# Masked cross-attention residual followed by a quantised gated feed-forward layer

A Trainium2 kernel in raw Bass, and a series of changes to it. Each change is traced through the code, then its result is given.

The kernel walks over batches of four token tiles: `batches` unrolls the first batch and the last two and loops over the rest with `Fori`. The sync engine loads inputs and weights and stores results, and TensorE does transposes and matmuls into PSUM. ScalarE does exponentials, Silu, tanh and PSUM copies, VectorE does statistics, gating, maxima and residuals, and GpSimd computes scale factors and rounds activations. Most slots overlap one tile's feed-forward work with later tiles' normalisation or the next batch's attention. All buffers are allocated by hand, and counting semaphores raised by the producers and awaited by the consumers carry the order between instructions that share a buffer.

## The inputs

The reference program's inputs, by name, type and shape:

~~~text
x: float32 [8, 512, 512]
ctx_2048: float32 [8, 64, 512]
mask_BxS2_bk0: bool [8, 64]
L0_ffn_w1: float32 [2048, 512]
L0_ffn_g1: float32 [512]
L0_ffn_w2: float32 [2048, 512]
L0_ffn_g2: float32 [512]
L0_ffn_w3: float32 [512, 2048]
L0_ffn_g3: float32 [2048]
~~~

## The kernel

This version passes the check below. Parts that the changes do not touch are left out, as marked.

~~~python
from contextlib import ExitStack
import concourse.bass as bass
from concourse import mybir
ALU = mybir.AluOpType
ACT = mybir.ActivationFunctionType
AX_X = mybir.AxisListType.X
F32 = mybir.dt.float32
BF16 = mybir.dt.bfloat16
I16 = mybir.dt.int16
U8 = mybir.dt.uint8
P = 128
NEG = 1e30
LN_EPS = 1e-5
RMS_EPS = 1e-8
ACT_MAX_FLOOR = 1e-4
QMAX = 127.0
MAGIC = 1.5 * 2.0 ** 23
CODE = 0x4000
def bit_ffn_xattn(nc, x, xT, ctx_rows, mask, maskT, w1T, w2T, w3T, g1, g2, g3, out):
    B, S, D = x.shape
    M = ctx_rows.shape[1]
    H = g3.shape[0]
    KD = D // P
    KH = H // P
    TPB = S // P
    NT = B * TPB
    NCH = 4
    CH = H // NCH
    HB = 8
    HALF = HB * P
    NHALF = H // HALF
    WC = 4
    WN = D * H // P // WC
    SPLIT = B // 2
    assert CH == 512 and KD * 2 == HB and TPB == 4 and 2 * M == P and D == 512
    with ExitStack() as ctx:
        def sb(name, shape, dt=F32):
            return ctx.enter_context(nc.sbuf_tensor(name, shape, dt))
        def ps(name, shape, dt=F32):
            return ctx.enter_context(nc.psum_tensor(name, shape, dt))
        def sem(name):
            return ctx.enter_context(nc.semaphore(name))
        X = sb("X", [P, NT * D])
# ... lines 44 to 104 left out
        NZ = 4
# ... lines 106 to 125 left out
        T = ps("T", [P, HB, P], BF16)
        DN = ps("DN", [P, D])
        R = [ps(f"R{i}", [P, D]) for i in range(2)]
# ... lines 129 to 220 left out
        def xtile(t):
            return X[:, bass.ds(t * D, D)]
        def lowhalf(v):
            return v.bitcast(BF16).rearrange("p (n two) -> p n two", two=2)[:, :, 0]
# ... lines 225 to 228 left out
        def batches(eng, slot):
            def four(b, **kw):
                for j in range(TPB):
                    slot(b, j, **kw)
            four(0, first=True, attn=True, prep=True)
            with eng.Fori(1, B - 2) as b:
                four(b, attn=True, prep=True)
            four(B - 2, attn=True)
            four(B - 1, last=True)
        def later(t, n=1):
            return not (isinstance(t, int) and t < n)
        @block.sync
        def _(sp):
            def load_ctxc(a):
                if later(a):
                    sp.wait_ge(s_cc_made, a)
                sp.dma_start(ctxc[:, :], ctx_rows[a]).then_inc(s_ctxc_in, 16)
            def load_ctxr(a):
                if later(a):
                    sp.wait_ge(s_ro_ps, 2 * a)
                for h in range(2):
                    sp.dma_start(ctxr[h * M:(h + 1) * M, :], ctx_rows[a]).then_inc(s_ctxr_in, 16)
            def load_xT(a):
                if later(a):
                    sp.wait_ge(s_scores_ps, a)
                sp.dma_start(xTs[:, :, :, :].rearrange("p k j q -> p (k j q)"), xT[a]).then_inc(s_xT_in, 16)
            def load_x(a):
                if later(a):
                    sp.wait_ge(s_x_in, a * 16)
                dst = X[:, bass.ds(a * (TPB * D), TPB * D)]
                sp.dma_start(dst, x[a].rearrange("(p j) d -> p (j d)", p=P)).then_inc(s_x_in, 16)
            def load_w(dst, w, k, landed):
                sp.dma_start(dst[:, k * WN:(k + 1) * WN], w[:, k * WN:(k + 1) * WN]).then_inc(landed, 16)
            def store(b, j, t):
                sp.wait_ge(s_x2_made, t + 1)
                dst = out[b].rearrange("(p j) d -> p j d", p=P)[:, j, :]
                sp.dma_start(dst, xtile(t)).then_inc(s_stored, 16)
            load_ctxc(0)
            load_xT(0)
            sp.dma_start(mask8[:, :], mask.partition_broadcast(P)).then_inc(s_mask_in, 16)
            sp.dma_start(mask8T[:, :], maskT).then_inc(s_mask_in, 16)
            load_x(0)
            for k in range(WC):
                load_w(stageA, w1T, k, w_in[0][k])
            load_ctxr(0)
            for k in range(WC):
                load_w(stageB[:, :], w2T, k, w_in[1][k])
            for i, g in enumerate((g1, g2)):
                sp.dma_start(g12b[:, i, :], g.partition_broadcast(P)).then_inc(s_gains_in, 16)
            load_ctxc(1)
            load_xT(1)
            load_x(1)
            sp.dma_start(g3b[:, :], g3.partition_broadcast(P)).then_inc(s_gain3_in, 16)
            load_ctxr(1)
            for k in range(WC):
                sp.wait_ge(s_w1_q, k + 1)
                load_w(stageA, w3T, k, w_in[2][k])
                if k < SPLIT - 2:
                    load_x(k + 2)
            sp.wait_ge(s_w3_q, WC)
            for a in range(SPLIT, B):
                load_x(a)
            def slot(b, j, first=False, last=False, attn=False, prep=False):
                if not (first and j < 2):
                    if j < 2:
                        store(b - 1, j + TPB - 2, b * TPB + j - 2)
                    else:
                        store(b, j - 2, b * TPB + j - 2)
                if prep and j == 0:
                    load_ctxc(b + 2)
                if prep and j == 1:
                    load_xT(b + 2)
                if prep and j == 3:
                    load_ctxr(b + 2)
            batches(sp, slot)
            for j in range(TPB - 2, TPB):
                store(B - 1, j, NT - TPB + j)
            sp.wait_ge(s_stored, 16 * NT)
        @block.gpsimd
        def _(pool):
# ... lines 309 to 315 left out
            pool.wait_ge(s_const_mhalf, 1)
            def attention(a):
                pool.wait_ge(s_x_mv, a + 1)
                pool.nop(nofuse=True)
                nc.gpsimd.tensor_scalar(xve[:, :], xmv[:, :, 1], 1.0, LN_EPS, ALU.mult, ALU.add).then_inc(s_x_ve, 1)
                pool.wait_ge(s_x_ve, a + 1)
                if later(a):
                    pool.wait_ge(s_prob_made, TPB * a)
                nc.gpsimd.tensor_tensor(xrs[:, :], xve[:, :], mhalf[:, :], ALU.pow).then_inc(s_x_rs, 1)
                pool.wait_ge(s_x_rs, a + 1)
                pool.nop(nofuse=True)
                nc.gpsimd.tensor_scalar(rs[:, :], xrs[:, :], float(D) ** -0.5, 0.0, ALU.mult, ALU.add).then_inc(s_rs_made, 1)
            def stage_a_mean(t, j):
                pool.wait_ge(s_x1_made, t + 1)
                if later(t):
                    pool.wait_ge(s_a_ga, 2 * t)
                pool.nop(nofuse=True)
                nc.gpsimd.tensor_scalar(anm[:, :], x1sum[:, j:j + 1], -1.0 / D, 0.0, ALU.mult, ALU.add).then_inc(s_a_nm, 1)
            def stage_a_root(t):
                pool.wait_ge(s_a_vs, t + 1)
                pool.nop(nofuse=True)
                nc.gpsimd.tensor_scalar(avk[:, :], avs[:, :], (1.0 + RMS_EPS) / D, RMS_EPS * LN_EPS,
                                        ALU.mult, ALU.add).then_inc(s_a_vk, 1)
                pool.wait_ge(s_a_vk, t + 1)
                if later(t):
                    pool.wait_ge(s_a_f, t)
                nc.gpsimd.tensor_tensor(ak[:, :], avk[:, :], mhalf[:, 0:1], ALU.pow).then_inc(s_a_k, 1)
            def stage_a_worth(t, z):
                pool.wait_ge(s_a_max, t + 1)
                if later(t, NZ):
                    pool.wait_ge(s_silu_made, NCH * (t - NZ + 1))
                nc.gpsimd.tensor_tensor(asc[z][:, :], aa[z % 2][:, :], wc[:, 0:2], ALU.mult).then_inc(s_a_sc, 1)
                pool.wait_ge(s_a_sc, t + 1)
                pool.nop(nofuse=True)
                nc.gpsimd.tensor_scalar(asq[z][:, :], asc[z][:, 1:2], asc[z][:, 1:2], 1.0 / H, ALU.mult, ALU.mult)\
                    .then_inc(s_a_sq, 1)
            def round_12(t):
                pool.wait_ge(s_a_f, t + 1)
                if later(t):
                    pool.wait_ge(s_t12_ps, t)
                pool.nop(nofuse=True)
                for i in range(2):
                    nc.gpsimd.tensor_scalar(v12[:, i, :], ga[:, i, :], af[:, i:i + 1], MAGIC + CODE,
                                            ALU.mult, ALU.add).then_inc(s_v12_made, 1)
            def gain_3(t, n):
                pool.wait_ge(s_hp_made, NCH * t + n + 1)
                if later(t):
                    pool.wait_ge(s_v3_made, NHALF * (t - 1) + n * NHALF // NCH + 1)
                part = slice(n * CH, (n + 1) * CH)
                nc.gpsimd.tensor_tensor(gh[:, part], hp[:, part], g3b[:, part], ALU.mult).then_inc(s_gh_made, 1)
            def stage_h_root(t, z):
                pool.wait_ge(s_sq_made, NHALF * (t + 1))
                nc.gpsimd.tensor_tensor(hs1[:, :], hss[:, 0:1], hss[:, 1:2], ALU.add).then_inc(s_h_sum, 1)
                pool.wait_ge(s_h_sum, t + 1)
                pool.nop(nofuse=True)
                nc.gpsimd.tensor_scalar(hve[:, :], hs1[:, :], asq[z][:, :], RMS_EPS, ALU.mult, ALU.add).then_inc(s_h_ve, 1)
                pool.wait_ge(s_h_ve, t + 1)
                nc.gpsimd.tensor_tensor(hk[:, :], hve[:, :], mhalf[:, 0:1], ALU.pow).then_inc(s_h_k, 1)
            def round_3(t):
                pool.wait_ge(s_h_f, t + 1)
                for h in range(NHALF):
                    if later(t):
                        pool.wait_ge(s_t3_ps, NHALF * (t - 1) + h + 1)
                    pool.nop(nofuse=True)
                    nc.gpsimd.tensor_scalar(v3[:, h * HALF:(h + 1) * HALF], gh[:, h * HALF:(h + 1) * HALF],
                                            hf[:, :], MAGIC + CODE, ALU.mult, ALU.add).then_inc(s_v3_made, 1)
            steps = [0]
            def step(ins):
                steps[0] += 1
                ins.then_inc(s_coef_step, 1)
                pool.wait_ge(s_coef_step, steps[0])
            def arctanh_series(i):
                cols = slice(i, i + 1)
                sv, r, sq = ws[:, cols], ser[:, cols], sqr[:, cols]
                pool.wait_ge(s_w_mean, i + 1)
                nc.gpsimd.tensor_scalar(arg[:, 0, cols], sv, 1.0, 1.0, ALU.mult, ALU.add).then_inc(s_coef_arg, 1)
                nc.gpsimd.tensor_scalar(arg[:, 1, cols], sv, -1.0, 1.0, ALU.mult, ALU.add).then_inc(s_coef_arg, 1)
                step(nc.gpsimd.tensor_tensor(sq, sv, sv, ALU.mult))
                step(nc.gpsimd.tensor_scalar(r, sq, 1.0 / 17, 1.0 / 15, ALU.mult, ALU.add))
                for k in range(13, 0, -2):
                    step(nc.gpsimd.tensor_scalar(r, r, sq, 1.0 / k, ALU.mult, ALU.add))
                step(nc.gpsimd.tensor_scalar(low[:, cols], sv, 0.25, 1.0, ALU.is_lt, ALU.mult))
                step(nc.gpsimd.tensor_scalar(r, r, sv, low[:, cols], ALU.mult, ALU.mult))
                step(nc.gpsimd.tensor_scalar(high[:, cols], low[:, cols], -0.5, 0.5, ALU.mult, ALU.add))
            def arctanh_choice(c0, c1, n):
                cols = slice(c0, c1)
                r = ser[:, cols]
                pool.wait_ge(s_coef_ln, n)
                step(nc.gpsimd.tensor_tensor(lns[:, 0, cols], lns[:, 0, cols], lns[:, 1, cols], ALU.subtract))
                step(nc.gpsimd.tensor_tensor(high[:, cols], high[:, cols], lns[:, 0, cols], ALU.mult))
                step(nc.gpsimd.tensor_tensor(r, r, high[:, cols], ALU.add))
                nc.gpsimd.tensor_scalar(wc[:, cols], r, 1.0 / QMAX, 0.0, ALU.mult, ALU.add).then_inc(s_coef_ready, 1)
                pool.wait_ge(s_coef_ready, n)
            attention(0)
            arctanh_series(0)
            stage_a_mean(0, 0)
            stage_a_root(0)
            round_12(0)
            stage_a_mean(1, 1)
            stage_a_root(1)
            arctanh_series(1)
            arctanh_choice(0, 2, 1)
            stage_a_worth(0, 0)
            pool.wait_ge(s_gain3_in, 16)
            def slot(b, j, first=False, last=False, attn=False, prep=False):
                t = b * TPB + j
                ahead = not (last and j >= TPB - 2)
                if first and j == 0:
                    pool.wait_ge(s_w2_q, WC)
                gain_3(t, 0)
                gain_3(t, 1)
                if not (last and j == TPB - 1):
                    round_12(t + 1)
                    stage_a_worth(t + 1, (j + 1) % NZ)
                if ahead:
                    stage_a_mean(t + 2, (j + 2) % TPB)
                if attn and j == 0:
                    attention(b + 1)
                gain_3(t, 2)
                gain_3(t, 3)
                stage_h_root(t, j % NZ)
                if ahead:
                    stage_a_root(t + 2)
                round_3(t)
                if first and j == 1:
                    arctanh_series(2)
                    arctanh_choice(2, 3, 2)
            batches(pool, slot)
        @block.scalar
        def _(act):
            def attention_ccT(a):
                act.wait_ge(s_ccT_ps, a + 1)
                if later(a):
                    act.wait_ge(s_scores_ps, a)
                nc.scalar.copy(ccT[:, :, :].rearrange("p k m -> p (k m)"), R[0][:, 0:KD * M]).then_inc(s_ccT_made, 1)
            def attention_exp(a):
                act.wait_ge(s_rs_made, a + 1)
                act.wait_ge(s_sd_made, a + 1)
                if later(a):
                    act.wait_ge(s_probT_ps, a)
                for j in range(TPB):
                    nc.scalar.activation(prob[:, j, :], sd[:, j, :], ACT.Exp, scale=rs[:, j:j + 1],
                                         accum_out=psum_p[:, j:j + 1]).then_inc(s_prob_made, 1)
            def attention_probT(a):
                act.wait_ge(s_probT_ps, a + 1)
                nc.scalar.copy(probT[:, :, :].rearrange("p i q -> p (i q)"), R[0][:, 0:TPB // 2 * P])\
                    .then_inc(s_probT_made, 1)
            def stage_a_var(t):
                act.wait_ge(s_a_nm, t + 1)
                if later(t):
                    act.wait_ge(s_a_vk, t)
                nc.scalar.activation(junk_a[:, :], xtile(t), ACT.Square, bias=anm[:, :], accum_out=avs[:, :])\
                    .then_inc(s_a_vs, 1)
            def evac_12(t, q):
                act.wait_ge(s_t12_ps, t + 1)
                nc.scalar.activation(q12T[q][:, :, :].rearrange("p k q -> p (k q)"), Tint.rearrange("p k q -> p (k q)"),
                                     ACT.Copy, bias=-float(CODE)).then_inc(s_q12_made, 1)
            def evac_3(t, h):
                act.wait_ge(s_t3_ps, NHALF * t + h + 1)
                if later(t):
                    act.wait_ge(s_down_ps, t)
                nc.scalar.activation(q3T[:, h * HB:(h + 1) * HB, :].rearrange("p k q -> p (k q)"),
                                     Tint.rearrange("p k q -> p (k q)"), ACT.Copy, bias=-float(CODE)).then_inc(s_q3_made, 1)
            def silu(t, n, z):
                act.wait_ge(s_up1_ps, NCH * t + n + 1)
                if n == 0:
                    act.wait_ge(s_a_sc, t + 1)
                if later(t) or n >= 2:
                    act.wait_ge(s_hp_made, NCH * t + n - 1)
                nc.scalar.activation(sg[n % 2][:, :], S1[n % 2][:, :], ACT.Silu, scale=asc[z][:, 0:1])\
                    .then_inc(s_silu_made, 1)
            def square(t, h):
                act.wait_ge(s_hp_made, NCH * t + (h + 1) * NCH // NHALF)
                if later(t):
                    act.wait_ge(s_h_sum, t)
                nc.scalar.activation(junk[:, h * HALF:(h + 1) * HALF], hp[:, h * HALF:(h + 1) * HALF], ACT.Square,
                                     accum_out=hss[:, h:h + 1]).then_inc(s_sq_made, 1)
            def weight_abs(i, src, k, done):
                act.wait_ge(w_in[i][k], 16)
                unused = (W1f, W2f, W3f)[i]
                nc.scalar.activation(unused[:, k * WN:(k + 1) * WN], src[:, k * WN:(k + 1) * WN], ACT.Abs,
                                     accum_out=wabs[:, i, k:k + 1]).then_inc(done, 1)
            def weight_tanh(i, src, k, done):
                act.wait_ge(s_w_inv, i + 1)
                chunk = src[:, k * WN:(k + 1) * WN]
                nc.scalar.activation(chunk, chunk, ACT.Tanh, scale=winv[:, i:i + 1]).then_inc(done, 1)
            def logs(c0, c1, n):
                act.wait_ge(s_coef_arg, 2 * c1)
                nc.scalar.activation(lns[:, :, c0:c1], arg[:, :, c0:c1], ACT.Ln).then_inc(s_coef_ln, 1)
            attention_ccT(0)
            weight_abs(0, stageA, 0, s_w1_abs)
            weight_abs(0, stageA, 1, s_w1_abs)
            attention_exp(0)
            weight_abs(0, stageA, 2, s_w1_abs)
            attention_probT(0)
            weight_tanh(0, stageA, 0, s_w1_tanh)
            weight_tanh(0, stageA, 1, s_w1_tanh)
            stage_a_var(0)
            weight_tanh(0, stageA, 2, s_w1_tanh)
            weight_tanh(0, stageA, 3, s_w1_tanh)
            for k in range(2, WC):
                weight_abs(1, stageB[:, :], k, s_w2_abs)
            stage_a_var(1)
            weight_tanh(1, stageB[:, :], 0, s_w2_tanh)
            evac_12(0, 0)
            weight_tanh(1, stageB[:, :], 1, s_w2_tanh)
            logs(0, 2, 1)
            def slot(b, j, first=False, last=False, attn=False, prep=False):
                t = b * TPB + j
                old = not (first and j == 0)
                for n in range(NCH):
                    silu(t, n, j % NZ)
                    if n < 2 and first and j == 0:
                        weight_tanh(1, stageB[:, :], n + 2, s_w2_tanh)
                    if n == 0 and attn and j == 0:
                        attention_ccT(b + 1)
                    if n == 1 and attn and j == 1:
                        attention_probT(b + 1)
                    if n >= 1 and first and j == 1:
                        weight_tanh(2, stageA, n - 1, s_w3_tanh)
                    if n in (1, 2) and old:
                        if n == 2:
                            square(t, 0)
                        evac_3(t - 1, n - 1)
                if not old:
                    square(t, 0)
                if not (last and j == TPB - 1):
                    evac_12(t + 1, (j + 1) % 2)
                square(t, 1)
                if first and j == 1:
                    weight_tanh(2, stageA, WC - 1, s_w3_tanh)
                if not (last and j >= TPB - 2):
                    stage_a_var(t + 2)
                if attn and j == 0:
                    attention_exp(b + 1)
                if first and j == 0:
                    for k in range(2, WC):
                        weight_abs(2, stageA, k, s_w3_abs)
                if first and j == 1:
                    logs(2, 3, 2)
            batches(act, slot)
            for h in range(NHALF):
                evac_3(NT - 1, h)
        @block.vector
        def _(dve):
            def attention_cc(a):
                dve.wait_ge(s_ctxc_in, 16 * (a + 1))
                nc.vector.bn_stats(cstat[:, :], ctxc[:, :]).then_inc(s_cc_stat, 1)
                dve.wait_ge(s_cc_stat, a + 1)
                dve.nop(nofuse=True)
                nc.vector.bn_aggr(cmean[:, :], cstat[:, :]).then_inc(s_cc_mean, 1)
                dve.wait_ge(s_cc_mean, a + 1)
                if later(a):
                    dve.wait_ge(s_ccT_ps, a)
                nc.vector.tensor_scalar(cc[:, :], ctxc[:, :], cmean[:, 0:1], mcol[:, bass.ds(a, 1)],
                                        ALU.subtract, ALU.mult).then_inc(s_cc_made, 1)
            def attention_xstat(a, tiles):
                if tiles[0] == 0:
                    dve.wait_ge(s_x_in, 16 * (a + 1))
                for j in tiles:
                    nc.vector.bn_stats(xstat[:, j, :], xtile(a * TPB + j)).then_inc(s_x_stat, 1)
                if tiles[-1] == TPB - 1:
                    dve.wait_ge(s_x_stat, TPB * (a + 1))
                    if later(a):
                        dve.wait_ge(s_x_ve, a)
                    dve.nop(nofuse=True)
                    for j in range(TPB):
                        ins = nc.vector.bn_aggr(xmv[:, j, :], xstat[:, j, :])
                    ins.then_inc(s_x_mv, 1)
            def attention_softmax(a):
                dve.wait_ge(s_scores_ps, a + 1)
                bias = mbias[:, bass.ds(a, 1), :].broadcast_to([P, TPB, M])
                nc.vector.tensor_tensor(sm[:, :, :], R[1][:, 0:TPB * M].rearrange("p (j m) -> p j m", j=TPB), bias,
                                        ALU.add).then_inc(s_scores_made, 1)
                dve.wait_ge(s_scores_made, a + 1)
                nc.vector.tensor_reduce(smax[:, :], sm[:, :, :], AX_X, ALU.max).then_inc(s_smax_made, 1)
                dve.wait_ge(s_smax_made, a + 1)
                if later(a):
                    dve.wait_ge(s_prob_made, TPB * a)
                nc.vector.tensor_tensor(sd[:, :, :], sm[:, :, :],
                                        smax[:, :].rearrange("p (j o) -> p j o", o=1).broadcast_to([P, TPB, M]),
                                        ALU.subtract).then_inc(s_sd_made, 1)
            def attention_norm(a):
                dve.wait_ge(s_prob_made, TPB * (a + 1))
                nc.vector.reciprocal(rinv[:, :], psum_p[:, :]).then_inc(s_rinv_made, 1)
                dve.wait_ge(s_rinv_made, a + 1)
                nc.vector.tensor_scalar(rval[:, :], rinv[:, :], valid[:, bass.ds(a, 1)], None, ALU.mult)\
                    .then_inc(s_rval_made, 1)
            def attention_x1(a, i):
                if i == 0:
                    dve.wait_ge(s_rval_made, a + 1)
                dve.wait_ge(s_ro_ps, 2 * a + i + 1)
                for e in range(2):
                    xt = xtile(a * TPB + 2 * i + e)
                    c = slice(2 * i + e, 2 * i + e + 1)
                    nc.vector.scalar_tensor_tensor(out=xt, in0=R[e][:, :], scalar=rval[:, c], in1=xt, op0=ALU.mult,
                                                   op1=ALU.add, accum_out=x1sum[:, c]).then_inc(s_x1_made, 1)
            def stage_a_gain(t):
                dve.wait_ge(s_a_nm, t + 1)
                if later(t):
                    dve.wait_ge(s_v12_made, 2 * t)
                for i in range(2):
                    nc.vector.scalar_tensor_tensor(out=ga[:, i, :], in0=xtile(t), scalar=anm[:, :], in1=g12b[:, i, :],
                                                   op0=ALU.add, op1=ALU.mult).then_inc(s_a_ga, 1)
            def stage_a_max(t):
                dve.wait_ge(s_a_ga, 2 * (t + 1))
                nc.vector.tensor_reduce(am[:, :], ga[:, :, :], AX_X, ALU.max, apply_absolute_value=True)\
                    .then_inc(s_a_am, 1)
            def stage_a_factor(t, q):
                dve.wait_ge(s_a_am, t + 1)
                dve.wait_ge(s_a_k, t + 1)
                if later(t, 2):
                    dve.wait_ge(s_a_sc, t - 1)
                nc.vector.tensor_scalar(aa[q][:, :], am[:, :], ak[:, :], ACT_MAX_FLOOR, ALU.mult, ALU.max).then_inc(s_a_max, 1)
                dve.wait_ge(s_a_max, t + 1)
                nc.vector.reciprocal(ar[:, :], aa[q][:, :]).then_inc(s_a_r, 1)
                dve.wait_ge(s_a_r, t + 1)
                nc.vector.tensor_scalar(af[:, :], ar[:, :], ak[:, :], QMAX, ALU.mult, ALU.mult).then_inc(s_a_f, 1)
            def gate(t, n):
                dve.wait_ge(s_silu_made, NCH * t + n + 1)
                dve.wait_ge(s_up2_ps, NCH * t + n + 1)
                if later(t):
                    dve.wait_ge(s_sq_made, NHALF * (t - 1) + n * NHALF // NCH + 1)
                nc.vector.tensor_tensor(hp[:, n * CH:(n + 1) * CH], sg[n % 2][:, :], S2[n % 2][:, :], ALU.mult)\
                    .then_inc(s_hp_made, 1)
            def max_3(t, n):
                dve.wait_ge(s_gh_made, NCH * t + n + 1)
                nc.vector.tensor_reduce(hm[:, n:n + 1], gh[:, n * CH:(n + 1) * CH], AX_X, ALU.max,
                                        apply_absolute_value=True).then_inc(s_gh_max, 1)
            def stage_h_factor(t, z, q):
                dve.wait_ge(s_h_k, t + 1)
                nc.vector.tensor_tensor(hkk[:, :], hk[:, :], asc[z][:, 1:2], ALU.mult).then_inc(s_h_kk, 1)
                dve.wait_ge(s_gh_max, NCH * (t + 1))
                nc.vector.tensor_reduce(hm1[:, :], hm[:, :], AX_X, ALU.max).then_inc(s_h_max, 1)
                dve.wait_ge(s_h_kk, t + 1)
                dve.wait_ge(s_h_max, t + 1)
                nc.vector.tensor_scalar(ha[q][:, :], hm1[:, :], hkk[:, :], ACT_MAX_FLOOR, ALU.mult, ALU.max).then_inc(s_h_a, 1)
                dve.wait_ge(s_h_a, t + 1)
                nc.vector.reciprocal(hr[:, :], ha[q][:, :]).then_inc(s_h_r, 1)
                dve.wait_ge(s_h_r, t + 1)
                nc.vector.tensor_scalar(hf[:, :], hr[:, :], hkk[:, :], QMAX, ALU.mult, ALU.mult).then_inc(s_h_f, 1)
            def worth_3(t, q):
                nc.vector.tensor_tensor(hsc[:, :], ha[q][:, :], wc[:, 2:3], ALU.mult).then_inc(s_h_sc, 1)
            def result(t):
                dve.wait_ge(s_down_ps, t + 1)
                dve.wait_ge(s_h_sc, t + 1)
                xt = xtile(t)
                nc.vector.scalar_tensor_tensor(out=xt, in0=DN[:, :], scalar=hsc[:, :], in1=xt, op0=ALU.mult,
                                               op1=ALU.add).then_inc(s_x2_made, 1)
            def weight_abs(i, src, k, done):
                dve.wait_ge(w_in[i][k], 16)
                nc.vector.tensor_reduce(wabs[:, i, k:k + 1], src[:, k * WN:(k + 1) * WN], AX_X, ALU.add,
                                        apply_absolute_value=True).then_inc(done, 1)
            def weight_mean(i):
                n = i + 1
                dve.wait_ge(s_w_tot, n)
                nc.vector.tensor_reduce(wsum[:, i:n], DN[:, 0:WC], AX_X, ALU.add).then_inc(s_w_totred, 1)
                dve.wait_ge(s_w_totred, n)
                nc.vector.tensor_scalar(ws[:, i:n], wsum[:, i:n], 1.0 / (D * H), None, ALU.mult).then_inc(s_w_mean, 1)
                nc.vector.tensor_scalar(wse[:, i:n], wsum[:, i:n], 1.0 / (D * H), RMS_EPS, ALU.mult, ALU.add).then_inc(s_w_eps, 1)
                dve.wait_ge(s_w_eps, n)
                nc.vector.reciprocal(winv[:, i:n], wse[:, i:n]).then_inc(s_w_inv, 1)
            def weight_round(src, dst, k, done_tanh, done):
                dve.wait_ge(done_tanh, k + 1)
                nc.vector.tensor_scalar(dst[:, k * WN:(k + 1) * WN], src[:, k * WN:(k + 1) * WN], MAGIC, MAGIC,
                                        ALU.add, ALU.subtract).then_inc(done, 1)
# ... lines 682 to 687 left out
            dve.wait_ge(s_mask_ready, 2)
            attention_cc(0)
            dve.wait_ge(s_mask_f, 1)
            nc.vector.tensor_reduce(valid[:, :], maskf[:, :, :], AX_X, ALU.max).then_inc(s_valid_ready, 1)
            dve.wait_ge(s_valid_ready, 1)
            attention_xstat(0, range(TPB))
            attention_softmax(0)
            attention_norm(0)
            weight_abs(0, stageA, 3, s_w1_abs)
            weight_mean(0)
            weight_abs(1, stageB[:, :], 0, s_w2_abs)
            attention_x1(0, 0)
            weight_round(stageA, W1f, 0, s_w1_tanh, s_w1_q)
            weight_abs(1, stageB[:, :], 1, s_w2_abs)
            dve.wait_ge(s_gains_in, 32)
            stage_a_gain(0)
            stage_a_max(0)
            stage_a_factor(0, 0)
            weight_round(stageA, W1f, 1, s_w1_tanh, s_w1_q)
            weight_mean(1)
            attention_x1(0, 1)
            weight_round(stageB[:, :], W2f, 0, s_w2_tanh, s_w2_q)
            weight_round(stageA, W1f, 2, s_w1_tanh, s_w1_q)
            weight_round(stageA, W1f, 3, s_w1_tanh, s_w1_q)
            stage_a_gain(1)
            stage_a_max(1)
            stage_a_factor(1, 1)
            attention_cc(1)
            weight_round(stageB[:, :], W2f, 1, s_w2_tanh, s_w2_q)
            attention_xstat(1, range(TPB))
            def slot(b, j, first=False, last=False, attn=False, prep=False):
                t = b * TPB + j
                ahead = not (last and j >= TPB - 2)
                if not (first and j < 2):
                    result(t - 2)
                gate(t, 0)
                if first and j == 1:
                    weight_mean(2)
                if first and j == 0:
                    weight_round(stageB[:, :], W2f, 2, s_w2_tanh, s_w2_q)
                gate(t, 1)
                if first and j == 0:
                    weight_round(stageB[:, :], W2f, 3, s_w2_tanh, s_w2_q)
                if attn and j == 1:
                    attention_norm(b + 1)
                max_3(t, 0)
                if prep and j == 2:
                    attention_xstat(b + 2, (1,))
                if prep and j == 3:
                    attention_cc(b + 2)
                gate(t, 2)
                if first and j == 1:
                    weight_round(stageA, W3f, 0, s_w3_tanh, s_w3_q)
                max_3(t, 1)
                if attn and j == 0:
                    attention_softmax(b + 1)
                if prep and j == 0:
                    attention_xstat(b + 2, (0,))
                gate(t, 3)
                if first and j == 1:
                    weight_round(stageA, W3f, 1, s_w3_tanh, s_w3_q)
                max_3(t, 2)
                if ahead:
                    stage_a_gain(t + 2)
                max_3(t, 3)
                if ahead:
                    stage_a_max(t + 2)
                stage_h_factor(t, j % NZ, j % 2)
                if ahead:
                    stage_a_factor(t + 2, j % 2)
                if first and j == 0:
                    for k in range(2):
                        weight_abs(2, stageA, k, s_w3_abs)
                if first and j == 1:
                    for k in range(2, WC):
                        weight_round(stageA, W3f, k, s_w3_tanh, s_w3_q)
                    dve.wait_ge(s_coef_ready, 2)
                if not (first and j == 0):
                    worth_3(t - 1, (j + 1) % 2)
                if attn and j in (1, 2):
                    attention_x1(b + 1, j - 1)
                if prep and j == 3:
                    attention_xstat(b + 2, (2, 3))
            batches(dve, slot)
            result(NT - 2)
# ... lines 773 to 776 left out
        def _(pe):
# ... lines 778 to 780 left out
            def attention_ccT(a):
                pe.wait_ge(s_cc_made, a + 1)
                if later(a):
                    pe.wait_ge(s_x1_made, TPB * a)
                pe.nop(nofuse=True)
                for k in range(KD):
                    mm = nc.tensor.transpose(R[0][:, k * M:(k + 1) * M], cc[:, k * P:(k + 1) * P], identf[0:M, 0:M])
                mm.then_inc(s_ccT_ps, 1)
            def attention_scores(a):
                pe.wait_ge(s_ccT_made, a + 1)
                pe.wait_ge(s_xT_in, 16 * (a + 1))
                for j in range(TPB):
                    for k in range(KD):
                        mm = nc.tensor.matmul(R[1][:, j * M:(j + 1) * M], xTs[:, k, j, :], ccT[:, k, :],
                                              start=(k == 0), stop=(k == KD - 1))
                mm.then_inc(s_scores_ps, 1)
            def attention_probT(a):
                pe.wait_ge(s_prob_made, TPB * (a + 1))
                for i in range(TPB // 2):
                    mm = nc.tensor.transpose(R[0][:, i * P:(i + 1) * P],
                                             prob[:, 2 * i:2 * i + 2, :].rearrange("p j m -> p (j m)"), identf[:, :])
                mm.then_inc(s_probT_ps, 1)
            def attention_readout(a, i):
                if i == 0:
                    pe.wait_ge(s_probT_made, a + 1)
                    pe.wait_ge(s_ctxr_in, 32 * (a + 1))
                else:
                    pe.wait_ge(s_x1_made, TPB * a + 2)
                for e in range(2):
                    mm = nc.tensor.matmul(R[e][:, :], probT[e * M:(e + 1) * M, i, :], ctxr[e * M:(e + 1) * M, :],
                                          start=True, stop=True)
                mm.then_inc(s_ro_ps, 1)
            def weight_total(i, done):
                pe.wait_ge(done, WC)
                if i > 0:
                    pe.wait_ge(s_w_totred, i)
                nc.tensor.matmul(DN[:, 0:WC], ones[:, :], wabs[:, i, :], start=True, stop=True).then_inc(s_w_tot, 1)
            def transpose_12(t):
                pe.wait_ge(s_v12_made, 2 * (t + 1))
                if isinstance(t, int) and t == 1:
                    pe.wait_ge(s_q12_made, 1)
                elif later(t):
                    pe.wait_ge(s_q3_made, NHALF * (t - 1))
                for i in range(2):
                    codes = lowhalf(v12[:, i, :])
                    for k in range(KD):
                        mm = nc.tensor.transpose(T[:, i * KD + k, :], codes[:, k * P:(k + 1) * P], identb[:, :])
                mm.then_inc(s_t12_ps, 1)
            def transpose_3(t, h, last=False):
                pe.wait_ge(s_v3_made, NHALF * t + h + 1)
                if h == 0:
                    pe.wait_ge(s_q12_made, t + 1 if last else t + 2)
                else:
                    pe.wait_ge(s_q3_made, NHALF * t + h)
                codes = lowhalf(v3[:, h * HALF:(h + 1) * HALF])
                for k in range(HB):
                    mm = nc.tensor.transpose(T[:, k, :], codes[:, k * P:(k + 1) * P], identb[:, :])
                mm.then_inc(s_t3_ps, 1)
            def up(t, n, q):
                if n == 0:
                    pe.wait_ge(s_q12_made, t + 1)
                for i, (bank, w, wq, done, used) in enumerate(((S1, W1q, s_w1_q, s_up1_ps, s_silu_made),
                                                               (S2, W2q, s_w2_q, s_up2_ps, s_hp_made))):
                    if later(t) or n >= 2:
                        pe.wait_ge(used, NCH * t + n - 1)
                    if not later(t):
                        pe.wait_ge(wq, n + 1)
                    for k in range(KD):
                        mm = nc.tensor.matmul(bank[n % 2][:, :], q12T[q][:, i * KD + k, :], w[:, n, k, :],
                                              start=(k == 0), stop=(k == KD - 1))
                    mm.then_inc(done, 1)
            def down(t):
                pe.wait_ge(s_q3_made, NHALF * (t + 1))
                if later(t):
                    pe.wait_ge(s_x2_made, t)
                for k in range(KH):
                    if not later(t) and k % (KH // WC) == 0:
                        pe.wait_ge(s_w3_q, k // (KH // WC) + 1)
                    mm = nc.tensor.matmul(DN[:, :], q3T[:, k, :], W3q[:, k, :], start=(k == 0), stop=(k == KH - 1))
                mm.then_inc(s_down_ps, 1)
            attention_ccT(0)
            attention_scores(0)
            attention_probT(0)
            weight_total(0, s_w1_abs)
            for i in range(2):
                attention_readout(0, i)
            transpose_12(0)
            weight_total(1, s_w2_abs)
            def slot(b, j, first=False, last=False, attn=False, prep=False):
                t = b * TPB + j
                old = not (first and j == 0)
                q = j % 2
                a = b + 1
                up(t, 0, q)
                if attn and j == 0:
                    attention_ccT(a)
                if first and j == 1:
                    weight_total(2, s_w3_abs)
                up(t, 1, q)
                if attn and j == 0:
                    attention_scores(a)
                if attn and j == 1:
                    attention_probT(a)
                if attn and j == 2:
                    attention_readout(a, 1)
                if old:
                    transpose_3(t - 1, 0)
                up(t, 2, q)
                if attn and j == 1:
                    attention_readout(a, 0)
                if old:
                    transpose_3(t - 1, 1)
                up(t, 3, q)
                if not (last and j == TPB - 1):
                    transpose_12(t + 1)
                if first and j == 1:
                    pe.wait_ge(s_w_totred, 3)
                if old:
                    down(t - 1)
# ... lines 900 to 903 left out
def kernel(**inputs):
# ... lines 905 to 907 left out
    P_ = 128
# ... lines 909 to 912 left out
    def blocks(w, chunks):
        K, N = w.shape
        w = w.reshape(K // P_, P_, chunks, N // chunks).transpose(1, 2, 0, 3)
        return np.ascontiguousarray(w).reshape(P_, K // P_ * N)
# ... lines 917 to 930 left out
    args = [nc.dram_tensor(f"in_{n}", a.shape, mybir.dt.from_np(a.dtype), kind="ExternalInput").ap()
            for n, a in arrays.items()]
    out = nc.dram_tensor("out_x2", (Bn, Sn, Dn), F32, kind="ExternalOutput").ap()
# ... lines 934 to 937 left out
~~~

## The check

Each version is built for the chip and then run in the instruction-level simulator with its race detector on. The run must end, and the outputs must be finite and agree with the reference within bounds. A version can fail by a data race (a PSUM bank conflict among them), a semaphore race, a deadlock, NaN or inf, wrong values, a read of memory that it has not written, or a refusal by the build. The simulator fills memory that was never written with NaN and refuses most reads of bytes that still belong to an earlier tile.

## Change 1, to the kernel above

~~~diff
--- before.py
+++ after.py
@@ -271,10 +271,10 @@
             for k in range(WC):
                 load_w(stageA, w1T, k, w_in[0][k])
             load_ctxr(0)
+            for i, g in enumerate((g1, g2)):
+                sp.dma_start(g12b[:, i, :], g.partition_broadcast(P)).then_inc(s_gains_in, 16)
             for k in range(WC):
                 load_w(stageB[:, :], w2T, k, w_in[1][k])
-            for i, g in enumerate((g1, g2)):
-                sp.dma_start(g12b[:, i, :], g.partition_broadcast(P)).then_inc(s_gains_in, 16)
             load_ctxc(1)
             load_xT(1)
             load_x(1)
@@ -410,12 +410,12 @@
             arctanh_series(0)
             stage_a_mean(0, 0)
             stage_a_root(0)
+            stage_a_mean(1, 1)
             round_12(0)
-            stage_a_mean(1, 1)
-            stage_a_root(1)
             arctanh_series(1)
             arctanh_choice(0, 2, 1)
             stage_a_worth(0, 0)
+            stage_a_root(1)
             pool.wait_ge(s_gain3_in, 16)
             def slot(b, j, first=False, last=False, attn=False, prep=False):
                 t = b * TPB + j
@@ -429,16 +429,17 @@
                     stage_a_worth(t + 1, (j + 1) % NZ)
                 if ahead:
                     stage_a_mean(t + 2, (j + 2) % TPB)
-                if attn and j == 0:
-                    attention(b + 1)
+                if first and j == 1:
+                    arctanh_series(2)
                 gain_3(t, 2)
                 gain_3(t, 3)
                 stage_h_root(t, j % NZ)
                 if ahead:
                     stage_a_root(t + 2)
+                if attn and j == 0:
+                    attention(b + 1)
                 round_3(t)
                 if first and j == 1:
-                    arctanh_series(2)
                     arctanh_choice(2, 3, 2)
             batches(pool, slot)
         @block.scalar
@@ -515,11 +516,11 @@
             weight_tanh(0, stageA, 3, s_w1_tanh)
             for k in range(2, WC):
                 weight_abs(1, stageB[:, :], k, s_w2_abs)
+            weight_tanh(1, stageB[:, :], 0, s_w2_tanh)
+            logs(0, 2, 1)
+            evac_12(0, 0)
             stage_a_var(1)
-            weight_tanh(1, stageB[:, :], 0, s_w2_tanh)
-            evac_12(0, 0)
             weight_tanh(1, stageB[:, :], 1, s_w2_tanh)
-            logs(0, 2, 1)
             def slot(b, j, first=False, last=False, attn=False, prep=False):
                 t = b * TPB + j
                 old = not (first and j == 0)
@@ -527,6 +528,9 @@
                     silu(t, n, j % NZ)
                     if n < 2 and first and j == 0:
                         weight_tanh(1, stageB[:, :], n + 2, s_w2_tanh)
+                    if n == 1 and first and j == 0:
+                        for k in range(2):
+                            weight_abs(2, stageA, k, s_w3_abs)
                     if n == 0 and attn and j == 0:
                         attention_ccT(b + 1)
                     if n == 1 and attn and j == 1:
@@ -549,8 +553,7 @@
                 if attn and j == 0:
                     attention_exp(b + 1)
                 if first and j == 0:
-                    for k in range(2, WC):
-                        weight_abs(2, stageA, k, s_w3_abs)
+                    weight_abs(2, stageA, 2, s_w3_abs)
                 if first and j == 1:
                     logs(2, 3, 2)
             batches(act, slot)
@@ -572,6 +575,8 @@
             def attention_xstat(a, tiles):
                 if tiles[0] == 0:
                     dve.wait_ge(s_x_in, 16 * (a + 1))
+                    if later(a):
+                        dve.wait_ge(s_x_mv, a)
                 for j in tiles:
                     nc.vector.bn_stats(xstat[:, j, :], xtile(a * TPB + j)).then_inc(s_x_stat, 1)
                 if tiles[-1] == TPB - 1:
@@ -706,15 +711,12 @@
             weight_round(stageA, W1f, 1, s_w1_tanh, s_w1_q)
             weight_mean(1)
             attention_x1(0, 1)
+            attention_cc(1)
             weight_round(stageB[:, :], W2f, 0, s_w2_tanh, s_w2_q)
             weight_round(stageA, W1f, 2, s_w1_tanh, s_w1_q)
             weight_round(stageA, W1f, 3, s_w1_tanh, s_w1_q)
             stage_a_gain(1)
-            stage_a_max(1)
-            stage_a_factor(1, 1)
-            attention_cc(1)
             weight_round(stageB[:, :], W2f, 1, s_w2_tanh, s_w2_q)
-            attention_xstat(1, range(TPB))
             def slot(b, j, first=False, last=False, attn=False, prep=False):
                 t = b * TPB + j
                 ahead = not (last and j >= TPB - 2)
@@ -725,6 +727,8 @@
                     weight_mean(2)
                 if first and j == 0:
                     weight_round(stageB[:, :], W2f, 2, s_w2_tanh, s_w2_q)
+                    stage_a_max(1)
+                    stage_a_factor(1, 1)
                 gate(t, 1)
                 if first and j == 0:
                     weight_round(stageB[:, :], W2f, 3, s_w2_tanh, s_w2_q)
@@ -742,6 +746,8 @@
                 if attn and j == 0:
                     attention_softmax(b + 1)
                 if prep and j == 0:
+                    if first:
+                        attention_xstat(1, range(TPB))
                     attention_xstat(b + 2, (0,))
                 gate(t, 3)
                 if first and j == 1:
@@ -749,18 +755,19 @@
                 max_3(t, 2)
                 if ahead:
                     stage_a_gain(t + 2)
+                if first and j == 1:
+                    weight_round(stageA, W3f, 2, s_w3_tanh, s_w3_q)
                 max_3(t, 3)
                 if ahead:
                     stage_a_max(t + 2)
+                if first and j == 1:
+                    weight_round(stageA, W3f, 3, s_w3_tanh, s_w3_q)
                 stage_h_factor(t, j % NZ, j % 2)
                 if ahead:
                     stage_a_factor(t + 2, j % 2)
                 if first and j == 0:
-                    for k in range(2):
-                        weight_abs(2, stageA, k, s_w3_abs)
-                if first and j == 1:
-                    for k in range(2, WC):
-                        weight_round(stageA, W3f, k, s_w3_tanh, s_w3_q)
+                    weight_abs(2, stageA, 3, s_w3_abs)
+                if first and j == 1:
                     dve.wait_ge(s_coef_ready, 2)
                 if not (first and j == 0):
                     worth_3(t - 1, (j + 1) % 2)
~~~

The change reorders start-up work on all engines but the tensor engine, moves attention(b + 1) later, and adds an s_x_mv wait to attention_xstat. Two things are to be checked: whether stage_a_factor(1, 1), now inside the first slot, and the GpSimd wait for s_w2_q can both be met without a cycle, and whether the bn_aggr reads of xstat finish before attention_xstat(2, (0,)) overwrites it.

VectorE raises `s_w2_q` for `stageB` chunks 0 and 1 before its slots, for chunk 2 behind `gate(0, 0)`, and for chunk 3 behind `stage_a_factor(1, 1)` and `gate(0, 1)`. The factor needs `s_a_k` at 2 from `stage_a_root(1)`, which GpSimd issues ahead of `pool.wait_ge(s_w2_q, WC)`. The root needs `stage_a_var(1)`, issued behind `logs(0, 2, 1)`. The logs need `s_coef_arg` at 4, from two `arctanh_series` calls ahead of the root. The second needs `weight_total(1, s_w2_abs)`, behind `transpose_12(0)`, which needs `round_12(0)`, ahead again. The gates need `silu`, whose `s_a_sc` comes from `stage_a_worth(0, 0)`, also ahead. No link lies behind the wait, so no cycle forms.

`attention_xstat(1, range(TPB))` ends with four `bn_aggr` reads, and the last raises `s_x_mv` to 2. The Trainium skill's page "PSUM — Partial Sum Buffer" calls VectorE's queue strict FIFO. `attention_xstat(2, (0,))` passes `dve.wait_ge(s_x_mv, a)` with `a` = 2 before `bn_stats` writes `xstat[:, 0, :]`, so the reads are finished. The later place of `attention(b + 1)` closes no cycle either: the GpSimd work now ahead of it needs ScalarE up to `stage_a_var(t + 2)` at most, which is issued before `attention_exp(b + 1)`.

Verdict: it passes the check.

Result: the version passed the check.

## Change 2, on top of change 1

This one passes the check and is taken as given; later changes start from it.

~~~diff
--- before.py
+++ after.py
@@ -372,6 +372,8 @@
                 pool.wait_ge(s_h_ve, t + 1)
                 nc.gpsimd.tensor_tensor(hk[:, :], hve[:, :], mhalf[:, 0:1], ALU.pow).then_inc(s_h_k, 1)
             def round_3(t):
+                if not later(t):
+                    pool.wait_ge(s_w2_q, 3)
                 pool.wait_ge(s_h_f, t + 1)
                 for h in range(NHALF):
                     if later(t):
@@ -421,7 +423,7 @@
                 t = b * TPB + j
                 ahead = not (last and j >= TPB - 2)
                 if first and j == 0:
-                    pool.wait_ge(s_w2_q, WC)
+                    pool.wait_ge(s_w2_q, 2)
                 gain_3(t, 0)
                 gain_3(t, 1)
                 if not (last and j == TPB - 1):
@@ -429,6 +431,8 @@
                     stage_a_worth(t + 1, (j + 1) % NZ)
                 if ahead:
                     stage_a_mean(t + 2, (j + 2) % TPB)
+                if attn and j == 0 and not first:
+                    attention(b + 1)
                 if first and j == 1:
                     arctanh_series(2)
                 gain_3(t, 2)
@@ -436,7 +440,7 @@
                 stage_h_root(t, j % NZ)
                 if ahead:
                     stage_a_root(t + 2)
-                if attn and j == 0:
+                if attn and j == 0 and first:
                     attention(b + 1)
                 round_3(t)
                 if first and j == 1:
@@ -478,11 +482,11 @@
                 nc.scalar.activation(q3T[:, h * HB:(h + 1) * HB, :].rearrange("p k q -> p (k q)"),
                                      Tint.rearrange("p k q -> p (k q)"), ACT.Copy, bias=-float(CODE)).then_inc(s_q3_made, 1)
             def silu(t, n, z):
-                act.wait_ge(s_up1_ps, NCH * t + n + 1)
                 if n == 0:
                     act.wait_ge(s_a_sc, t + 1)
                 if later(t) or n >= 2:
                     act.wait_ge(s_hp_made, NCH * t + n - 1)
+                act.wait_ge(s_up1_ps, NCH * t + n + 1)
                 nc.scalar.activation(sg[n % 2][:, :], S1[n % 2][:, :], ACT.Silu, scale=asc[z][:, 0:1])\
                     .then_inc(s_silu_made, 1)
             def square(t, h):
@@ -519,16 +523,17 @@
             weight_tanh(1, stageB[:, :], 0, s_w2_tanh)
             logs(0, 2, 1)
             evac_12(0, 0)
-            stage_a_var(1)
-            weight_tanh(1, stageB[:, :], 1, s_w2_tanh)
             def slot(b, j, first=False, last=False, attn=False, prep=False):
                 t = b * TPB + j
                 old = not (first and j == 0)
                 for n in range(NCH):
                     silu(t, n, j % NZ)
-                    if n < 2 and first and j == 0:
-                        weight_tanh(1, stageB[:, :], n + 2, s_w2_tanh)
+                    if n == 0 and first and j == 0:
+                        weight_tanh(1, stageB[:, :], 1, s_w2_tanh)
+                        stage_a_var(1)
+                        weight_tanh(1, stageB[:, :], 2, s_w2_tanh)
                     if n == 1 and first and j == 0:
+                        weight_tanh(1, stageB[:, :], 3, s_w2_tanh)
                         for k in range(2):
                             weight_abs(2, stageA, k, s_w3_abs)
                     if n == 0 and attn and j == 0:
@@ -545,15 +550,17 @@
                     square(t, 0)
                 if not (last and j == TPB - 1):
                     evac_12(t + 1, (j + 1) % 2)
+                if first and j == 0:
+                    weight_abs(2, stageA, 2, s_w3_abs)
                 square(t, 1)
                 if first and j == 1:
                     weight_tanh(2, stageA, WC - 1, s_w3_tanh)
                 if not (last and j >= TPB - 2):
                     stage_a_var(t + 2)
+                if first and j == 0:
+                    weight_abs(2, stageA, 3, s_w3_abs)
                 if attn and j == 0:
                     attention_exp(b + 1)
-                if first and j == 0:
-                    weight_abs(2, stageA, 2, s_w3_abs)
                 if first and j == 1:
                     logs(2, 3, 2)
             batches(act, slot)
@@ -746,11 +753,13 @@
                 if attn and j == 0:
                     attention_softmax(b + 1)
                 if prep and j == 0:
-                    if first:
-                        attention_xstat(1, range(TPB))
-                    attention_xstat(b + 2, (0,))
+                    if not first:
+                        attention_xstat(b + 2, (0,))
                 gate(t, 3)
-                if first and j == 1:
+                if first and j == 0:
+                    attention_xstat(1, range(TPB))
+                if first and j == 1:
+                    attention_xstat(2, (0,))
                     weight_round(stageA, W3f, 1, s_w3_tanh, s_w3_q)
                 max_3(t, 2)
                 if ahead:
@@ -765,8 +774,6 @@
                 stage_h_factor(t, j % NZ, j % 2)
                 if ahead:
                     stage_a_factor(t + 2, j % 2)
-                if first and j == 0:
-                    weight_abs(2, stageA, 3, s_w3_abs)
                 if first and j == 1:
                     dve.wait_ge(s_coef_ready, 2)
                 if not (first and j == 0):
@@ -871,8 +878,8 @@
             weight_total(0, s_w1_abs)
             for i in range(2):
                 attention_readout(0, i)
+            weight_total(1, s_w2_abs)
             transpose_12(0)
-            weight_total(1, s_w2_abs)
             def slot(b, j, first=False, last=False, attn=False, prep=False):
                 t = b * TPB + j
                 old = not (first and j == 0)
@@ -881,9 +888,9 @@
                 up(t, 0, q)
                 if attn and j == 0:
                     attention_ccT(a)
+                up(t, 1, q)
                 if first and j == 1:
                     weight_total(2, s_w3_abs)
-                up(t, 1, q)
                 if attn and j == 0:
                     attention_scores(a)
                 if attn and j == 1:
~~~

## Change 3, on top of change 2

~~~diff
--- before.py
+++ after.py
@@ -431,8 +431,6 @@
                     stage_a_worth(t + 1, (j + 1) % NZ)
                 if ahead:
                     stage_a_mean(t + 2, (j + 2) % TPB)
-                if attn and j == 0 and not first:
-                    attention(b + 1)
                 if first and j == 1:
                     arctanh_series(2)
                 gain_3(t, 2)
@@ -440,7 +438,7 @@
                 stage_h_root(t, j % NZ)
                 if ahead:
                     stage_a_root(t + 2)
-                if attn and j == 0 and first:
+                if attn and j == 0:
                     attention(b + 1)
                 round_3(t)
                 if first and j == 1:
~~~

The change gives attention(b + 1) one place in every batch, after stage_a_root(t + 2) and before round_3(t), where batches after the first had it before gain_3(t, 2). Two things are to be checked: whether everything GpSimd waits for ahead of attention(b + 1) can complete before attention_exp(b + 1) gets s_rs_made, and whether xmv is kept until attention has read it and raised s_x_ve.

With `j` = 0, GpSimd now reaches `attention(b + 1)` behind `gain_3(t, 3)`, `stage_h_root` and `stage_a_root(t + 2)`. These need `gate(t, 3)`, `s_sq_made` at 2(t + 1) and `s_a_vs` at t + 3. ScalarE issues the slot's four `silu`, both `square` and `stage_a_var(t + 2)` before `attention_exp(b + 1)`. On the way its `evac_12` needs `round_12(t + 1)` and its variance needs `stage_a_mean`, both ahead of the attention on GpSimd, while `evac_3(t - 1, n - 1)` needs `round_3(t - 1)` from the slot before. VectorE's `attention_softmax(b + 1)`, ahead of `gate(t, 3)`, needs the new scores and the previous batch's `s_prob_made`. So `s_rs_made` reaches b + 2 and `attention_exp` proceeds.

Each `attention` raises `s_x_ve` once, so `attention(b + 1)` brings it to b + 2. The next writer of `xmv` is `attention_xstat(b + 2, (2, 3))` at `j` = 3, whose `dve.wait_ge(s_x_ve, a)` asks for exactly b + 2. The values stay until they are read, and that read itself needs only `s_x_mv` at b + 2, raised for batch b + 1.

Verdict: it passes the check.

Result: the version passed the check.

## Change 4, on top of change 2

~~~diff
--- before.py
+++ after.py
@@ -482,11 +482,11 @@
                 nc.scalar.activation(q3T[:, h * HB:(h + 1) * HB, :].rearrange("p k q -> p (k q)"),
                                      Tint.rearrange("p k q -> p (k q)"), ACT.Copy, bias=-float(CODE)).then_inc(s_q3_made, 1)
             def silu(t, n, z):
+                act.wait_ge(s_up1_ps, NCH * t + n + 1)
                 if n == 0:
                     act.wait_ge(s_a_sc, t + 1)
                 if later(t) or n >= 2:
                     act.wait_ge(s_hp_made, NCH * t + n - 1)
-                act.wait_ge(s_up1_ps, NCH * t + n + 1)
                 nc.scalar.activation(sg[n % 2][:, :], S1[n % 2][:, :], ACT.Silu, scale=asc[z][:, 0:1])\
                     .then_inc(s_silu_made, 1)
             def square(t, h):
@@ -520,9 +520,11 @@
             weight_tanh(0, stageA, 3, s_w1_tanh)
             for k in range(2, WC):
                 weight_abs(1, stageB[:, :], k, s_w2_abs)
+            stage_a_var(1)
             weight_tanh(1, stageB[:, :], 0, s_w2_tanh)
+            evac_12(0, 0)
+            weight_tanh(1, stageB[:, :], 1, s_w2_tanh)
             logs(0, 2, 1)
-            evac_12(0, 0)
             def slot(b, j, first=False, last=False, attn=False, prep=False):
                 t = b * TPB + j
                 old = not (first and j == 0)
~~~

The change moves the s_up1_ps wait to the head of silu and, in the scalar prologue, adds stage_a_var(1) and weight_tanh of stageB chunk 1 and moves logs(0, 2, 1) last; the slot is unchanged. Two things are to be checked: whether each stageB chunk gets one tanh before s_w2_tanh admits its weight_round, and whether s_a_vs counts one stage_a_var per tile.

ScalarE's prologue now runs the tanh of `stageB` chunks 0 and 1, bringing `s_w2_tanh` to 2. The first slot still holds `weight_tanh(1, stageB[:, :], 1, s_w2_tanh)` behind `silu(0, 0)`, so chunk 1 gets a second tanh, in place. VectorE's `weight_round(stageB[:, :], W2f, 1, s_w2_tanh, s_w2_q)` waits for 2, is admitted by the prologue, and reads that chunk, columns 2048 to 4095. The repeated tanh waits only for `s_w_inv` at 2. The `silu` before it waits for `s_up1_ps` and `s_a_sc` at 1, and neither needs the second increment of `s_w2_q`. ScalarE therefore rewrites chunk 1 while VectorE may still be reading it.

The repeat also lifts `s_w2_tanh` to 3, admitting the round of chunk 2 before its own tanh. `stage_a_var(1)` likewise runs twice, so `s_a_vs` reaches 3 and `stage_a_root(2)` can pass before `stage_a_var(2)`. Both faults follow the repeated tanh on ScalarE, so the write into chunk 1 is met first: a data race on `stageB`.

Verdict: it fails with a data race.

Result: the version failed with a data race.

~~~text
RaceCondition: Single-core race (core 0)
WRITE(stageB) without proper synchronization with prior op READ(stageB) which is DVE instruction #53, but this WRITE is only synchronized with DVE instructions through #42.
Prior Instruction I-2011 : DVE TensorScalarPtr wait:S[w2_tanh]>=2 out=[dt.bfloat16@W2q_set+2048:[[8192, 128], [1, 2048]]] in=[dt.float32@stageB_set+2048:[[8192, 128], [1, 2048]], 12582912, 12582912] op0=AluOpType.add reverse0=False op1=AluOpType.subtract reverse1=False apply_transpose=False is_tensor_scalar_addr=False is_scalar_tensor_tensor=False is_tensor_tensor_scan=False negate_second_output=False  update:S[w2_q]++1
[cut]
~~~
